# A change to a kernel

A Trainium2 kernel in raw Bass. Each change is traced through the code before it is run; then its result is given, and at the end why.

## The inputs

From the reference program:

~~~python
kernel_name = 'mk_adj_resnorm_d2_adj_r2_c2de1d'
~~~

The reference program's inputs, by name, type and shape:

~~~text
x: float32 [128, 64, 512]
adj: float32 [64, 64]
L0_gnn_W_lang: float32 [512, 512]
L0_gnn_W_grav: float32 [512, 512]
L0_gnn_W_V: float32 [512, 512]
L0_gnn_W_O: float32 [512, 512]
L0_gnn_gate_logit: float32 []
L0_gnn_log_sigma: float32 []
L1_gnn_bias: float32 [512]
~~~

## The kernel

This version passes the check below. Parts that the changes do not touch are left out, as marked.

~~~python
from contextlib import ExitStack
import concourse.bass as bass
from concourse import mybir
GRAPHS, NODES, DIM = 128, 64, 512
PART = 128
TOKENS = GRAPHS * NODES
BLOCK = 512
NB = TOKENS // BLOCK
TPB = BLOCK // PART
DC = DIM // PART
TRI = DC * (DC + 1) // 2
FILLS = 2 * DC + TPB
RING = 4
SQUARE = 32
QUADRANTS = PART // SQUARE
WARM_UP = 8
EPS = 1e-8
LN_EPS = 1e-5
STEPS = ("HI_A HI_B MERGED_A MERGED TURNED SUM_1 SUM_2 SUM_3 SUM_4 SUM_5 SUM_6 SUM_7 SUM DIAG SQ SQ_MAX GRAV_ROWS "
         "SCALE_TURNED COS_ROWS DIST COS A_LANG A_GRAV DEG DEG_MAX DEG_INV FACTOR SCALED K_SUM K_TURNED").split()
ATTN_STEPS = len(STEPS)
(HI_B, MERGED, TURNED, SUM, DIAG, SQ, SQ_MAX, GRAV_ROWS, SCALE_TURNED, COS_ROWS, DIST, COS, A_GRAV, DEG, DEG_MAX,
 DEG_INV, FACTOR, SCALED, K_SUM, K_TURNED) = (STEPS.index(name) + 1 for name in (
     "HI_B MERGED TURNED SUM DIAG SQ SQ_MAX GRAV_ROWS SCALE_TURNED COS_ROWS DIST COS A_GRAV DEG DEG_MAX DEG_INV "
     "FACTOR SCALED K_SUM K_TURNED").split())
def tri(i, j):
    return (i * DC - i * (i - 1) // 2 + (j - i)) * PART
def build(nc, x, xT, adj, w_lang, w_grav, w_v, w_oT, gate, log_sigma, bias, eyes, out):
    fp32, fp32r = mybir.dt.float32, mybir.dt.float32r
    ALU, ACT, AX = mybir.AluOpType, mybir.ActivationFunctionType, mybir.AxisListType
    x_blk = x.rearrange("(s t p) d -> s p t d", t=TPB, p=PART)
    out_blk = out.rearrange("(s t p) d -> s p t d", t=TPB, p=PART)
    with ExitStack() as ctx:
        def sb(name, shape, dt=fp32):
            return ctx.enter_context(nc.sbuf_tensor(name, shape, dt))
        def sem(name):
            return ctx.enter_context(nc.semaphore(name))
        h = sb("h", [PART, TPB, DIM])
        hT = sb("hT", [PART, DC, BLOCK])
        hT_parts = [sb(f"hT_parts{p}", [PART, DC, TPB, 4, NODES], fp32r) for p in range(2)]
        hT_lo = sb("hT_lo", [PART, DC, BLOCK], fp32r)
        UT_parts = sb("UT_parts", [PART, DC, 2, 2, BLOCK], fp32r)
        UT_hi, UT_lo = UT_parts[:, :, 0, :, :], UT_parts[:, :, 1, :, :]
        y_hi = sb("y_hi", [PART, TPB, DIM], fp32r)
        y_lo = sb("y_lo", [PART, TPB, DIM], fp32r)
        U_hi = [sb(f"U_hi{w}", [PART, TRI * PART], fp32r) for w in range(2)]
        U_lo = [sb(f"U_lo{w}", [PART, TRI * PART], fp32r) for w in range(2)]
        MT_hi = sb("MT_hi", [PART, DC, DIM], fp32r)
        MT_lo = sb("MT_lo", [PART, DC, DIM], fp32r)
        P = sb("P", [PART, TPB, 2, NODES])
        turned = sb("turned", [PART, TPB, 2, NODES])
        turned_off = sb("turned_off", [PART, TPB, 2, SQUARE])
        S = sb("S", [PART, 2, TPB, NODES])
        D = sb("D", [PART, 2, TPB, NODES])
        scale_turned = sb("scale_turned", [PART, 2, TPB, SQUARE])
        scale_cols = sb("scale_cols", [PART, 2, TPB, NODES])
        K = sb("K", [PART, TPB, NODES])
        K_turned = sb("K_turned", [PART, TPB, NODES])
        KT = sb("KT", [PART, TPB, PART])
        KT_hi = sb("KT_hi", [PART, TPB, PART], fp32r)
        KT_lo = sb("KT_lo", [PART, TPB, PART], fp32r)
        r = sb("r", [PART, TPB, DIM])
        h1_hi = sb("h1_hi", [PART, TPB, DIM], fp32r)
        h1_lo = sb("h1_lo", [PART, TPB, DIM], fp32r)
        o = sb("o", [PART, TPB, DIM])
        h1_full = h
# ... lines 67 to 70 left out
        W1_lo = sb("W1_lo", [PART, PART], fp32r)
        eye = sb("eye", [PART, NODES])
        adj2 = sb("adj2", [PART, NODES])
        mask = sb("mask", [PART, NODES])
        bias_b = sb("bias_b", [PART, DIM])
        bias_hi = sb("bias_hi", [1, DIM], fp32r)
# ... lines 77 to 86 left out
        minus_half = sb("minus_half", [PART, TPB])
        minus_one = sb("minus_one", [PART, TPB])
        ln_eps = sb("ln_eps", [PART, TPB])
        st = [sb(f"st{n}", [PART, TPB, 6]) for n in range(2)]
        mv = [sb(f"mv{n}", [PART, TPB, 2]) for n in range(2)]
        var_e = [sb(f"var_e{n}", [PART, TPB]) for n in range(2)]
        rstd = [sb(f"rstd{n}", [PART, TPB]) for n in range(2)]
        neg_m = [sb(f"neg_m{n}", [PART, TPB]) for n in range(2)]
        shift = [sb(f"shift{n}", [PART, TPB]) for n in range(2)]
        ring = [ctx.enter_context(nc.psum_tensor(f"ring{b}", [PART, BLOCK], fp32))
                for b in range(RING)]
        tiles = ctx.enter_context(nc.psum_tensor("tiles", [PART, TPB, 2, 2, 2 * NODES], fp32))
        hi_rows = (slice(NODES, PART), slice(0, NODES))
        lo_rows = (slice(0, NODES), slice(NODES, PART))
        P_rows = [P[g * NODES:(g + 1) * NODES, :, :, :].rearrange("p t w n -> p t (w n)") for g in range(2)]
        mix_bank = [tiles[:, t, :, :, :].rearrange("p g v n -> p (g v n)") for t in range(TPB)]
        ky_bank = [mix_bank[TPB - 2 + t % 2] for t in range(TPB)]
        w_loaded = [sem(f"w_loaded{n}") for n in range(4 * DC)]
        small_loaded = sem("small_loaded")
        hT_loaded = sem("hT_loaded")
        h_loaded = sem("h_loaded")
        out_stored = sem("out_stored")
        w_hi_ready = sem("w_hi_ready")
        w_lo_ready = sem("w_lo_ready")
        act_setup = sem("act_setup")
        exps_ready = sem("exps_ready")
        dve_setup = sem("dve_setup")
        pool_setup = sem("pool_setup")
        hT_hi_ready = sem("hT_hi_ready")
        hT_lo_ready = sem("hT_lo_ready")
        hT_lo_side = sem("hT_lo_side")
        proj_filled = sem("proj_filled")
        proj_hi = sem("proj_hi")
        proj_lo = sem("proj_lo")
        gram_filled = sem("gram_filled")
        hi_hi_ready = sem("hi_hi_ready")
        off_ready = sem("off_ready")
        attn_step = sem("attn_step")
        scale_own = sem("scale_own")
        scale_off = sem("scale_off")
        rnorm_ready = sem("rnorm_ready")
        exp_ready = sem("exp_ready")
        kt_diag = sem("kt_diag")
        kt_off = sem("kt_off")
        kt_hi_ready = sem("kt_hi_ready")
        kt_lo_ready = sem("kt_lo_ready")
        ky_filled = sem("ky_filled")
        ky_taken = sem("ky_taken")
        stat = [sem(f"stat{n}") for n in range(2)]
        ln_step = [sem(f"ln_step{n}") for n in range(2)]
        h1_ready = sem("h1_ready")
        h1_lo_ready = sem("h1_lo_ready")
# ... lines 139 to 148 left out
        SMALL_LOADS = 6
# ... lines 150 to 152 left out
        def ge(eng, semaphore, value):
            if not isinstance(value, int) or value > 0:
                eng.wait_ge(semaphore, value)
        def live(s, back):
            return not isinstance(s, int) or 0 <= s - back < NB
        def pipeline(eng, iteration):
            iteration(0, 0)
            iteration(1, 1)
            with eng.Fori(1, NB // 2 - 1) as i:
                iteration(2 * i, 0)
                iteration(2 * i + 1, 1)
            for s in range(NB - 2, NB + 2):
                iteration(s, s % 2)
        def fills_before(s, n):
            late = DC if isinstance(s, int) and s == 0 and n < 2 * DC else 0
            return FILLS * (s + 1) + n - late
        def mirror_square(q):
            m = q ^ 1
            return (turned_off[q * SQUARE:(q + 1) * SQUARE, :, :, :],
                    turned[m * SQUARE:(m + 1) * SQUARE, :, :, q % 2 * SQUARE:(q % 2 + 1) * SQUARE])
        def kt_square(q, m):
            dst = KT[q * SQUARE:(q + 1) * SQUARE, :, m * SQUARE:(m + 1) * SQUARE]
            src = K_turned[m * SQUARE:(m + 1) * SQUARE, :, q % 2 * SQUARE:(q % 2 + 1) * SQUARE]
            return dst, src
        def scale_square(q, m):
            dst = scale_cols[q * SQUARE:(q + 1) * SQUARE, :, :, m % 2 * SQUARE:(m % 2 + 1) * SQUARE]
            return dst, scale_turned[m * SQUARE:(m + 1) * SQUARE, :, :, :]
        def is_last(k):
            return isinstance(k, int) and k == NB - 1
        HALF = TPB // 2
# ... lines 183 to 185 left out
        def _(sp):
            def load_weight(n, w):
                for c in range(DC):
                    if n == 3:
                        sp.wait_ge(w_lo_ready, c + 1)
                    sp.dma_start(w_raw[n][:, c, :], w[c * PART:(c + 1) * PART, :])\
                        .then_inc(w_loaded[n * DC + c], 16)
# ... lines 193 to 198 left out
            for g in range(2):
                sp.dma_start(adj2[g * NODES:(g + 1) * NODES, :], adj).then_inc(small_loaded, 16)
            sp.dma_start(bias_b[:, :], bias.to_broadcast([PART, DIM])).then_inc(small_loaded, 16)
            sp.dma_start(scal[:, 0:1], gate.to_broadcast([PART, 1])).then_inc(small_loaded, 16)
# ... lines 203 to 228 left out
        def _(pe):
            def three_pass(dst, terms, done, start=True, stop=True):
                last = None
                for n, (a_hi, a_lo, b_hi, b_lo) in enumerate(terms):
                    pe.matmul(dst, a_hi, b_hi, start=(start and n == 0), stop=False)
                    pe.matmul(dst, a_hi, b_lo, start=False, stop=False)
                    last = pe.matmul(dst, a_lo, b_hi, start=False, stop=(stop and n == len(terms) - 1))
                if done is not None:
                    last.then_inc(done, 1)
# ... lines 238 to 262 left out
            def value_weights():
                pe.wait_ge(w_lo_ready, 4 * DC)
                for i in range(DC):
                    pe.wait_ge(proj_lo, 4 * DC + i - RING + 1)
                    sl = slice(i * PART, (i + 1) * PART)
                    three_pass(ring[i % RING][:, :],
                               [(y_hi[:, k, sl], y_lo[:, k, sl], h1_hi[:, k, :], h1_lo[:, k, :])
                                for k in range(DC)], proj_filled)
            def project(s, p, w, j):
                n = w * DC + j
                ge(pe, proj_lo, fills_before(s, n) - RING + 1)
                three_pass(ring[n % RING][:, :],
                           [(U_hi[w][:, tri(i, j):tri(i, j) + PART], U_lo[w][:, tri(i, j):tri(i, j) + PART],
                             hT_parts[p][:, i, :, 1:3, :], hT_parts[p][:, i, :, 0:4:3, :])
                            for i in range(j + 1)], proj_filled)
            def value_tile(s, p, t):
                if isinstance(s, int) and s == 0 and t == 0:
                    pe.wait_ge(proj_lo, 5 * DC)
                n = 2 * DC + t
                ge(pe, proj_lo, fills_before(s, n) - RING + 1)
                sl = slice(t * PART, (t + 1) * PART)
                if t == 0:
                    pe.wait_ge(hT_lo_side, 2 * (s + 1))
                three_pass(ring[n % RING][:, :],
                           [(hT_parts[p][:, c, t, 1:3, :].rearrange("p v n -> p (v n)"), hT_lo[:, c, sl],
                             MT_hi[:, c, :], MT_lo[:, c, :])
                            for c in range(DC)], proj_filled)
            def gram_tile(s, p, t):
                if t == 2:
                    ge(pe, ky_taken, TPB * s)
                for g in range(2):
                    nodes = slice(t * PART + g * NODES, t * PART + (g + 1) * NODES)
                    for j in range(DC):
                        if t == 0 and g == 0 and j == 0:
                            pe.wait_ge(proj_lo, fills_before(s, 2 * DC - 1))
                        if t == 0 and g == 0 and j == DC - 1:
                            pe.wait_ge(proj_lo, fills_before(s, 2 * DC - 1) + 1)
                        both = hT_parts[p][:, j, t, 2 * g:2 * g + 2, :].rearrange("p v n -> p (v n)")
                        last = pe.matmul(tiles[:, t, g, :, :], both,
                                         UT_parts[:, j, :, :, nodes], start=(j == 0), stop=(j == DC - 1))
                if t == TPB - 1:
                    last.then_inc(gram_filled, 1)
            def attend_tile(k, t):
                if t == 0:
                    pe.wait_ge(kt_lo_ready, k + 1)
                    if not is_last(k):
                        ge(pe, mix_taken, TPB * k)
                if is_last(k) and t < 2:
                    pe.wait_ge(mix_copied, t + 2)
                if t >= 2:
                    pe.wait_ge(ky_taken, TPB * k + t - 1)
                if is_last(k) and t >= 1:
                    pe.wait_ge(y_lo_pool, t)
                three_pass(ky_bank[t],
                           [(KT_hi[:, t, :], KT_lo[:, t, :], y_hi[:, t, :], y_lo[:, t, :])], ky_filled)
            def mix_tile(k, t):
                if is_last(k):
                    pe.wait_ge(h1_lo_dve, t + 1)
                else:
                    pe.wait_ge(h1_lo_ready, TPB * k + t + 1)
                three_pass(mix_bank[t],
                           [(W1_hi[:, :], W1_lo[:, :], h1_hi[:, t, :], h1_lo[:, t, :])], mix_filled,
                           start=not is_last(k))
            def iteration(s, p):
                cur, prev = live(s, 0), live(s, 1)
                if cur:
                    pe.wait_ge(hT_lo_ready, 2 * (s + 1))
                    for j in range(DC):
# ... lines 331 to 334 left out
                    project(s, p, 1, 3)
                if isinstance(s, int) and s == 0:
                    value_weights()
                    pe.wait_ge(dve_setup, 8)
                if prev:
                    attend_tile(s - 1, 0)
                    attend_tile(s - 1, 1)
                if cur:
                    gram_tile(s, p, 0)
                if prev:
                    attend_tile(s - 1, 2)
                if cur:
                    gram_tile(s, p, 1)
                if prev:
                    attend_tile(s - 1, 3)
                if cur:
                    value_tile(s, p, 0)
                    gram_tile(s, p, 2)
                    gram_tile(s, p, 3)
                if is_last(s):
                    value_tile(s, p, 1)
                    pe.wait_ge(attn_step, ATTN_STEPS * s + MERGED)
                    mix_tile(s - 1, 0)
                    mix_tile(s - 1, 1)
                    value_tile(s, p, 2)
                    mix_tile(s - 1, 2)
                    mix_tile(s - 1, 3)
                    value_tile(s, p, 3)
                elif is_last(s - 1):
                    pe.wait_ge(mix_taken, TPB * (s - 2) + 1)
                    pe.wait_ge(mix_copied, 1)
                    for t in range(TPB):
                        if t >= 2:
                            pe.wait_ge(ky_taken, TPB * (s - 1) + t + 1)
                        pe.matmul(mix_bank[t], ones[:, :], bias_hi[:, :], start=True, stop=False)
                        pe.matmul(mix_bank[t], ones[:, :], bias_lo[:, :], start=False, stop=False)
                    for t in range(TPB):
                        mix_tile(s - 1, t)
                elif cur:
                    value_tile(s, p, 1)
                    value_tile(s, p, 2)
                    if prev:
                        pe.wait_ge(attn_step, ATTN_STEPS * s + MERGED)
                        mix_tile(s - 1, 0)
                        mix_tile(s - 1, 1)
                    value_tile(s, p, 3)
                    if prev:
                        mix_tile(s - 1, 2)
                        mix_tile(s - 1, 3)
            pipeline(pe, iteration)
        @block.scalar
        def _(act):
            def split_weight(n):
                for c in range(DC):
                    act.wait_ge(w_loaded[n * DC + c], 16)
                    act.activation(w_hi[n][:, c, :], w_raw[n][:, c, :], ACT.Copy).then_inc(w_hi_ready, 1)
            def split_hT(k, p):
                act.wait_ge(hT_loaded, 16 * (k + 1))
                act.activation(hT_parts[p][:, :, :, 1:3, :].rearrange("p c t v n -> p c t (v n)"),
                               hT[:, :, :].rearrange("p c (t n) -> p c t n", t=TPB), ACT.Copy)\
                    .then_inc(hT_hi_ready, 1)
            split_weight(0)
# ... lines 397 to 399 left out
            for w in range(2):
# ... lines 401 to 403 left out
                for i in range(DC):
                    act.wait_ge(proj_filled, fill + 1)
                    act.activation(U_hi[w][:, tri(i, i):tri(i, i) + PART], ring[fill % RING][:, 0:PART],
                                   ACT.Copy, scale=0.5).then_inc(act_setup, 1)
                    if i < DC - 1:
                        act.activation(U_hi[w][:, tri(i, i) + PART:tri(i, i) + (DC - i) * PART],
                                       ring[fill % RING][:, PART:DIM - i * PART], ACT.Copy)\
                            .then_inc(act_setup, 1)
                    fill += 1
# ... lines 413 to 415 left out
            def take_hi(s, n, dst):
                act.wait_ge(proj_filled, fills_before(s, n) + 1)
                act.activation(dst, ring[n % RING][:, :], ACT.Copy).then_inc(proj_hi, 1)
            def take_last_y(k, t):
                n = 2 * DC + t
                take_hi(k, n, y_hi[:, t, :])
                act.activation(y_last[:, t, :], ring[n % RING][:, :], ACT.Copy).then_inc(y_copied, 1)
            def norm_tile(n, t, dst, src, done):
                act.activation(dst, src, ACT.Identity, bias=shift[n][:, t:t + 1],
                               scale=rstd[n][:, t:t + 1]).then_inc(done, 1)
            def iteration(s, p):
                cur, prev, prev2 = live(s, 0), live(s, 1), live(s, 2)
                def h1_hi_tile(t):
                    norm_tile(0, t, h1_hi[:, t, :], r[:, t, :], h1_ready)
                def h1_tile(t):
                    if prev:
                        if t == 0:
                            act.wait_ge(ln_step[0], 4 * s)
                        h1_hi_tile(t)
                        norm_tile(0, t, r[:, t, :], r[:, t, :], h1_ready)
                def take_u(n):
                    if cur:
                        take_hi(s, n, UT_hi[:, n % DC, n // DC, :])
                def take_y(t):
                    if cur:
                        take_hi(s, 2 * DC + t, y_hi[:, t, :])
                def out_tile(t):
                    if prev2 and is_last(s - 2):
                        if t % HALF == 0:
                            act.wait_ge(ln_step[1], 4 * (s - 2) + 4 * (t // HALF + 1))
                        if t < TPB - 1:
                            norm_tile(1, t, o_last[:, t, :], mix_bank[t], out_ready)
                    elif prev2:
                        if t == 0:
                            act.wait_ge(ln_step[1], 4 * (s - 1))
                        norm_tile(1, t, o[:, t, :], o[:, t, :], out_ready)
                take_u(0)
                take_u(1)
                take_u(2)
                if prev:
                    act.wait_ge(attn_step, ATTN_STEPS * (s - 1) + K_TURNED)
                    for q in range(QUADRANTS):
                        dst, src = kt_square(q, q)
                        act.activation(dst, src, ACT.Copy).then_inc(kt_diag, 1)
                take_u(3)
                take_u(DC)
                if prev:
                    act.wait_ge(kt_diag, QUADRANTS * s)
                    act.wait_ge(kt_off, QUADRANTS * s)
                    act.activation(KT_hi[:, :, :], KT[:, :, :], ACT.Copy).then_inc(kt_hi_ready, 1)
                if is_last(s - 1):
                    take_last_y(s - 1, TPB - 1)
                if live(s, -1):
                    split_hT(s + 1, 1 - p)
                take_u(DC + 1)
                take_u(DC + 2)
                take_u(DC + 3)
                if cur:
                    act.wait_ge(hT_lo_ready, 2 * (s + 1))
                    ge(act, proj_filled, fills_before(s, 0))
                    for g in range(2):
                        act.activation(hT_lo[:, :, :].rearrange("p c (t g n) -> p c t g n", t=TPB, g=2)[:, :, :, g, :],
                                       hT_parts[p][:, :, :, 3 * g, :].bitcast(fp32), ACT.Copy).then_inc(hT_lo_side, 1)
                out_tile(0)
                out_tile(1)
                out_tile(2)
                out_tile(3)
                if isinstance(s, int) and s == 0:
                    for i in range(DC):
                        act.wait_ge(proj_filled, 4 * DC + i + 1)
                        act.activation(MT_hi[:, i, :], ring[i % RING][:, :], ACT.Copy).then_inc(act_setup, 1)
                def scale_squares():
                    act.wait_ge(attn_step, ATTN_STEPS * s + SCALE_TURNED)
                    for q in range(QUADRANTS):
                        dst, src = scale_square(q, q)
                        act.activation(dst, src, ACT.Copy).then_inc(scale_own, 1)
                def gram_hi():
                    act.wait_ge(gram_filled, s + 1)
                    for g in range(2):
                        act.activation(P_rows[g], tiles[hi_rows[g], :, g, 0, :], ACT.Copy).then_inc(hi_hi_ready, 1)
                def mirror_squares():
                    act.wait_ge(attn_step, ATTN_STEPS * s + TURNED)
                    for q in range(QUADRANTS):
                        dst, src = mirror_square(q)
                        act.activation(dst, src, ACT.Copy).then_inc(off_ready, 1)
                def exponentials():
                    act.wait_ge(attn_step, ATTN_STEPS * s + DIST)
                    act.activation(S[:, 1, :, :], S[:, 1, :, :], ACT.Exp, scale=neg_c[:, 0:1])\
                        .then_inc(exp_ready, 1)
                if is_last(s):
                    take_y(0)
                    gram_hi()
                    h1_tile(0)
                    h1_tile(1)
                    mirror_squares()
                    h1_tile(2)
# ... lines 512 to 515 left out
                    for t in range(1, TPB):
                        act.wait_ge(mix_filled, TPB * (s - 1) + t + 1)
                        act.activation(o[:, t, :], mix_bank[t], ACT.Copy).then_inc(mix_copied, 1)
                        if t < TPB - 1:
                            take_last_y(s, t)
                elif is_last(s - 1):
                    for half in range(2):
                        a, b = half * HALF, half * HALF + 1
# ... lines 524 to 526 left out
                        norm_tile(0, b, r[:, b, :], r[:, b, :], h1_ready)
                elif cur:
                    take_y(0)
                    gram_hi()
# ... lines 531 to 543 left out
        def _(dve):
            def split_weight(n):
                for c in range(DC):
                    dve.wait_ge(w_hi_ready, n * DC + c + 1)
                    dve.tensor_tensor(w_lo[n][:, c, :], w_raw[n][:, c, :], w_hi[n][:, c, :].bitcast(fp32),
                                      ALU.subtract).then_inc(w_lo_ready, 1)
            split_weight(0)
            split_weight(1)
            split_weight(2)
            def small_constants():
# ... lines 554 to 556 left out
                dve.wait_ge(dve_setup, 1)
                dve.tensor_tensor(mask[:, :], adj2[:, :], mask[:, :], ALU.subtract).then_inc(dve_setup, 1)
                dve.tensor_tensor(adj2[:, :], adj2[:, :], adj2[:, :], ALU.mult).then_inc(dve_setup, 1)
                dve.wait_ge(dve_setup, 3)
# ... lines 561 to 564 left out
                for g in range(2):
                    rows = slice(g * NODES, (g + 1) * NODES)
                    dve.tensor_tensor(W1[rows, rows], adj2[rows, :], eye[rows, :],
                                      ALU.add).then_inc(dve_setup, 1)
                dve.wait_ge(dve_setup, 6)
                dve.tensor_tensor(bias_lo[:, :], bias_b[0:1, :], bias_hi[:, :].bitcast(fp32), ALU.subtract)
# ... lines 571 to 575 left out
                dve.tensor_scalar(neg_c[:, :], wtmp[:, 1:2], -0.5, None, ALU.mult).then_inc(dve_setup, 1)
                dve.tensor_scalar(wtmp[:, 2:3], wtmp[:, 0:1], 1.0, None, ALU.add).then_inc(dve_setup, 1)
                dve.wait_ge(dve_setup, 10)
                dve.reciprocal(wtmp[:, 3:4], wtmp[:, 2:3]).then_inc(dve_setup, 1)
# ... lines 580 to 602 left out
            def take_lo(s, n, dst, hi):
                dve.wait_ge(proj_hi, FILLS * s + n + 1)
                dve.tensor_tensor(dst, ring[n % RING][:, :], hi.bitcast(fp32), ALU.subtract)\
                    .then_inc(proj_lo, 1)
            eye_b = eye[:, :].unsqueeze(1).to_broadcast([PART, 2 * TPB, NODES])
            mask_t = mask[:, :].unsqueeze(1).to_broadcast([PART, TPB, NODES])
            def over_cols(v):
                return v.unsqueeze(2).to_broadcast([PART, v.shape[1], NODES])
# ... lines 611 to 615 left out
            def iteration(s, p):
                cur, prev, prev2 = live(s, 0), live(s, 1), live(s, 2)
                def attn(k, step):
                    dve.wait_ge(attn_step, ATTN_STEPS * k + step)
                def take_u(n):
                    if cur:
                        take_lo(s, n, UT_lo[:, n % DC, n // DC, :], UT_hi[:, n % DC, n // DC, :])
                def take_y(t):
                    if cur:
                        take_lo(s, 2 * DC + t, y_lo[:, t, :], y_hi[:, t, :])
                def statistics(n, t, src):
                    dve.bn_stats(st[n][:, t, :], src).then_inc(stat[n], 1)
                def aggregate(n, tiles=range(TPB)):
                    for t in tiles:
                        dve.bn_aggr(mv[n][:, t, :], st[n][:, t, :]).then_inc(stat[n], 1)
                def residual(t):
                    if prev:
                        if t == 0:
                            dve.wait_ge(h_loaded, 16 * s)
                        dve.wait_ge(ky_filled, TPB * (s - 1) + t + 1)
                        dve.tensor_tensor(r[:, t, :], ky_bank[t], h[:, t, :], ALU.add)\
                            .then_inc(ky_taken, 1)
                def residual_statistics(t):
                    if prev:
                        dve.wait_ge(ky_taken, TPB * (s - 1) + t + 1)
                        statistics(0, t, r[:, t, :])
                def add_bias(t):
                    if prev:
                        if t == 0:
                            ge(dve, out_stored, 16 * (s - 1))
                        dve.wait_ge(mix_filled, TPB * (s - 1) + t + 1)
                        dve.tensor_tensor(o[:, t, :], mix_bank[t], bias_b[:, :], ALU.add)\
                            .then_inc(mix_taken, 1)
                def out_statistics(t):
                    if prev:
                        dve.wait_ge(mix_taken, TPB * (s - 1) + t + 1)
                        statistics(1, t, o[:, t, :])
                def attention_weights(k):
                    attn(k, COS)
                    dve.scalar_tensor_tensor(S[:, 0, :, :], S[:, 0, :, :], 0.0, mask_t, ALU.max, ALU.mult)\
                        .then_inc(attn_step, 1)
                    dve.wait_ge(exp_ready, k + 1)
                    dve.scalar_tensor_tensor(S[:, 1, :, :], S[:, 1, :, :], 1.0, mask_t, ALU.min, ALU.mult)\
                        .then_inc(attn_step, 1)
                    attn(k, A_GRAV)
                    dve.reduce_sum(deg_all, S_all, AX.X).then_inc(attn_step, 1)
                    attn(k, DEG)
                    dve.tensor_scalar(deg_all, deg_all, EPS, None, ALU.max).then_inc(attn_step, 1)
                    attn(k, DEG_MAX)
                    dve.reciprocal(deg_all, deg_all).then_inc(attn_step, 1)
                    attn(k, DEG_INV)
                    dve.tensor_tensor(deg_all, deg_all, gain_all, ALU.mult).then_inc(attn_step, 1)
                    attn(k, FACTOR)
                    dve.tensor_tensor(S_all, S_all, over_cols(deg_all), ALU.mult).then_inc(attn_step, 1)
                def turn_weights(k):
                    attn(k, SCALED)
                    dve.tensor_tensor(K[:, :, :], S[:, 0, :, :], S[:, 1, :, :], ALU.add).then_inc(attn_step, 1)
                    attn(k, K_SUM)
                    dve.transpose(K_turned[:, :, :], K[:, :, :]).then_inc(attn_step, 1)
                    attn(k, K_TURNED)
                    for q in range(QUADRANTS):
                        dst, src = kt_square(q, q ^ 1)
                        dve.tensor_copy(dst, src).then_inc(kt_off, 1)
                def halves(n, base, row_statistics):
                    for half in range(2):
                        tiles = range(half * HALF, (half + 1) * HALF)
                        for t in tiles:
                            row_statistics(t)
                        dve.wait_ge(stat[n], base + 2 * HALF * half + HALF)
                        dve.memset(anchor[:, :], 0.0)
                        aggregate(n, tiles)
                def last_h1():
                    def full(t):
                        dve.wait_ge(ln_step[0], 4 * (s - 1) + 4 * (t // HALF + 1))
                        dve.tensor_scalar(h1_full[:, t, :], r[:, t, :], rstd[0][:, t:t + 1],
                                          shift[0][:, t:t + 1], ALU.mult, ALU.add).then_inc(h1_full_dve, 1)
                    def rest(t, src, full_ready, full_count, hi_count):
                        dve.wait_ge(full_ready, full_count)
                        dve.wait_ge(h1_ready, hi_count)
                        dve.tensor_tensor(h1_lo[:, t, :], src[:, t, :], h1_hi[:, t, :].bitcast(fp32),
                                          ALU.subtract).then_inc(h1_lo_dve, 1)
                    full(0)
                    rest(0, h1_full, h1_full_dve, 1, LAST_H1 + 1)
# ... lines 699 to 701 left out
                    rest(3, r, h1_ready, LAST_H1 + 6, LAST_H1 + 6)
                if prev2 and is_last(s - 2):
                    t = TPB - 1
                    dve.wait_ge(ln_step[1], 4 * (s - 2) + 8)
                    dve.tensor_scalar(o_last[:, t, :], mix_bank[t], rstd[1][:, t:t + 1], shift[1][:, t:t + 1],
                                      ALU.mult, ALU.add).then_inc(out_ready_dve, 1)
                def rest_of_out_statistics():
                    for t in range(1, TPB):
                        if is_last(s - 1):
                            dve.wait_ge(mix_biased, t)
                        else:
                            dve.wait_ge(mix_taken, TPB * (s - 2) + t + 1)
                        statistics(1, t, o[:, t, :])
                    dve.wait_ge(stat[1], 2 * TPB * (s - 2) + TPB)
                    dve.memset(anchor[:, :], 0.0)
                    aggregate(1)
                take_u(0)
                if prev and not is_last(s - 1):
                    attention_weights(s - 1)
                take_u(1)
                take_u(2)
                if prev and not is_last(s - 1):
                    turn_weights(s - 1)
                take_u(3)
                take_u(DC)
                if prev:
                    dve.wait_ge(kt_hi_ready, s)
                    dve.tensor_tensor(KT_lo[:, :, :], KT[:, :, :], KT_hi[:, :, :].bitcast(fp32), ALU.subtract)\
                        .then_inc(kt_lo_ready, 1)
                if prev2 and cur:
                    rest_of_out_statistics()
                take_u(DC + 1)
                take_u(DC + 2)
                if is_last(s - 1):
                    rest_of_out_statistics()
                take_u(DC + 3)
                if isinstance(s, int) and s == 0:
                    for i in range(DC):
                        dve.wait_ge(act_setup, setup_taken + i + 1)
                        dve.tensor_tensor(MT_lo[:, i, :], ring[i % RING][:, :],
                                          MT_hi[:, i, :].bitcast(fp32), ALU.subtract).then_inc(proj_lo, 1)
                if prev and is_last(s - 1):
                    def residual_and_statistics(t):
                        residual(t)
                        residual_statistics(t)
                    halves(0, 2 * TPB * (s - 1), residual_and_statistics)
                    last_h1()
                elif prev:
                    residual(0)
                    residual(1)
                    residual_statistics(0)
                    residual_statistics(1)
                    residual(2)
                    residual_statistics(2)
                    residual(3)
                    residual_statistics(3)
                    dve.wait_ge(stat[0], 2 * TPB * (s - 1) + TPB)
                    dve.memset(anchor[:, :], 0.0)
                    aggregate(0)
                def gram():
                    dve.wait_ge(hi_hi_ready, 2 * (s + 1))
                    for g in range(2):
                        dve.tensor_tensor(P_rows[g], tiles[hi_rows[g], :, g, 1, :], P_rows[g], ALU.add)\
                            .then_inc(attn_step, 1)
                    attn(s, HI_B)
                    for g in range(2):
                        dve.tensor_tensor(P_rows[g], tiles[lo_rows[g], :, g, 0, :], P_rows[g], ALU.add)\
                            .then_inc(attn_step, 1)
                    attn(s, MERGED)
                    dve.transpose(turned[:, :, :, :], P[:, :, :, :]).then_inc(attn_step, 1)
                    attn(s, TURNED)
                    for q in range(QUADRANTS):
                        rows, cols = slice(q * SQUARE, (q + 1) * SQUARE), slice(
                            q % 2 * SQUARE, (q % 2 + 1) * SQUARE)
                        dve.tensor_tensor(S[rows, :, :, cols].rearrange("p w t n -> p t w n"),
                                          P[rows, :, :, cols], turned[rows, :, :, cols], ALU.add)\
                            .then_inc(attn_step, 1)
                    if not is_last(s):
                        take_y(1)
                    dve.wait_ge(off_ready, QUADRANTS * (s + 1))
                    for q in range(QUADRANTS):
                        rows, cols = slice(q * SQUARE, (q + 1) * SQUARE), slice(
                            (1 - q % 2) * SQUARE, (2 - q % 2) * SQUARE)
                        dve.tensor_tensor(S[rows, :, :, cols].rearrange("p w t n -> p t w n"),
                                          P[rows, :, :, cols], turned_off[rows, :, :, :], ALU.add)\
                            .then_inc(attn_step, 1)
                    attn(s, SUM)
                    dve.tensor_tensor(D_all, S_all, eye_b, ALU.mult).then_inc(attn_step, 1)
                    attn(s, DIAG)
                    dve.reduce_sum(scale_all, D_all, AX.X).then_inc(attn_step, 1)
                    attn(s, SQ)
                    dve.tensor_scalar(sq_max[:, :], scale[:, 0, :], EPS * EPS, None, ALU.max)\
                        .then_inc(attn_step, 1)
                    dve.scalar_tensor_tensor(S[:, 1, :, :], S[:, 1, :, :], -2.0, over_cols(scale[:, 1, :]),
                                             ALU.mult, ALU.add).then_inc(attn_step, 1)
                def scale_rows():
                    dve.wait_ge(rnorm_ready, s + 1)
                    dve.transpose(scale_turned[:, :, :, :].rearrange("p w t n -> p (w t) n"),
                                  scale_all.unsqueeze(2).to_broadcast([PART, 2 * TPB, SQUARE]))\
                        .then_inc(attn_step, 1)
                    dve.tensor_tensor(S[:, 0, :, :], S[:, 0, :, :], over_cols(scale[:, 0, :]), ALU.mult)\
                        .then_inc(attn_step, 1)
                def scale_columns():
                    attn(s, SCALE_TURNED)
                    for q in range(QUADRANTS):
                        dst, src = scale_square(q, q ^ 1)
                        dve.tensor_copy(dst, src).then_inc(scale_off, 1)
                    dve.wait_ge(scale_off, QUADRANTS * (s + 1))
                    dve.wait_ge(scale_own, QUADRANTS * (s + 1))
                    attn(s, COS_ROWS)
                    dve.tensor_tensor(S[:, 1, :, :], scale_cols[:, 1, :, :], S[:, 1, :, :], ALU.add)\
                        .then_inc(attn_step, 1)
                    dve.tensor_tensor(S[:, 0, :, :], scale_cols[:, 0, :, :], S[:, 0, :, :], ALU.mult)\
                        .then_inc(attn_step, 1)
                if is_last(s):
                    gram()
                    add_bias(0)
# ... lines 819 to 824 left out
                elif is_last(s - 1):
                    def mix_statistics(t):
                        dve.wait_ge(mix_filled, TPB * (s - 1) + t + 1)
                        statistics(1, t, mix_bank[t])
                    halves(1, 2 * TPB * (s - 1), mix_statistics)
                elif cur:
                    take_y(0)
                    gram()
# ... lines 833 to 843 left out
        def _(pool):
            pool.memset(W1[:, :], 0.0).then_inc(pool_setup, 1)
            pool.memset(KT[:, :, :], 0.0).then_inc(pool_setup, 1)
            pool.memset(minus_half[:, :], -0.5).then_inc(pool_setup, 1)
            pool.memset(minus_one[:, :], -1.0).then_inc(pool_setup, 1)
            pool.memset(ln_eps[:, :], LN_EPS).then_inc(pool_setup, 1)
            pool.wait_ge(pool_setup, 5)
            def split_hT(k, p):
                pool.wait_ge(hT_hi_ready, k + 1)
                for g in range(2):
                    pool.tensor_tensor(hT_parts[p][:, :, :, 3 * g, :],
                                       hT[:, :, :].rearrange("p c (t g n) -> p c t g n", t=TPB, g=2)[:, :, :, g, :],
                                       hT_parts[p][:, :, :, 1 + g, :].bitcast(fp32), ALU.subtract)\
                        .then_inc(hT_lo_ready, 1)
            def norm_factors(n, k, tiles=range(TPB), part=0):
                sl = slice(tiles[0], tiles[-1] + 1)
                step = 4 * k + 4 * part
                pool.wait_ge(stat[n], 2 * TPB * k + 2 * len(tiles) * (part + 1))
                pool.tensor_tensor(var_e[n][:, sl], mv[n][:, sl, 1], ln_eps[:, sl], ALU.add)\
                    .then_inc(ln_step[n], 1)
                pool.tensor_tensor(neg_m[n][:, sl], mv[n][:, sl, 0], minus_one[:, sl], ALU.mult)\
                    .then_inc(ln_step[n], 1)
                pool.wait_ge(ln_step[n], step + 2)
                pool.tensor_tensor(rstd[n][:, sl], var_e[n][:, sl], minus_half[:, sl], ALU.pow)\
                    .then_inc(ln_step[n], 1)
                pool.wait_ge(ln_step[n], step + 3)
                pool.tensor_tensor(shift[n][:, sl], neg_m[n][:, sl], rstd[n][:, sl], ALU.mult)\
                    .then_inc(ln_step[n], 1)
            def norm_halves(n, k):
                for half in range(2):
                    norm_factors(n, k, range(half * HALF, (half + 1) * HALF), half)
            def iteration(s, p):
                cur, prev, prev2 = live(s, 0), live(s, 1), live(s, 2)
                def h1_rest(t):
                    if prev and not is_last(s - 1):
                        pool.wait_ge(h1_ready, 2 * (TPB * (s - 1) + t + 1))
                        pool.tensor_tensor(h1_lo[:, t, :], r[:, t, :], h1_hi[:, t, :].bitcast(fp32),
                                           ALU.subtract).then_inc(h1_lo_ready, 1)
                if prev2 and is_last(s - 2):
                    norm_halves(1, s - 2)
                elif prev2:
                    norm_factors(1, s - 2)
                if live(s, -1):
                    split_hT(s + 1, 1 - p)
                if prev and is_last(s - 1):
                    norm_halves(0, s - 1)
                elif prev:
                    norm_factors(0, s - 1)
                def inverse_norms():
                    pool.wait_ge(attn_step, ATTN_STEPS * s + SQ_MAX)
                    pool.tensor_tensor(scale[:, 0, :], sq_max[:, :], minus_half[:, :], ALU.pow)\
                        .then_inc(rnorm_ready, 1)
                h1_rest(0)
                h1_rest(1)
                h1_rest(2)
                h1_rest(3)
                if cur:
                    inverse_norms()
                if is_last(s):
                    for t in range(1, TPB):
                        pool.wait_ge(mix_copied, t)
                        pool.tensor_tensor(o[:, t, :], o[:, t, :], bias_b[:, :], ALU.add)\
                            .then_inc(mix_biased, 1)
                        pool.wait_ge(y_copied, t)
                        pool.tensor_tensor(y_lo[:, t, :], y_last[:, t, :], y_hi[:, t, :].bitcast(fp32),
                                           ALU.subtract).then_inc(y_lo_pool, 1)
            split_hT(0, 0)
            pipeline(pool, iteration)
def kernel(x, adj, L0_gnn_W_lang, L0_gnn_W_grav, L0_gnn_W_V, L0_gnn_W_O, L0_gnn_gate_logit,
           L0_gnn_log_sigma, L1_gnn_bias):
# ... lines 914 to 917 left out
    arrays = {
# ... lines 919 to 927 left out
        "bias": np.ascontiguousarray(L1_gnn_bias).reshape(1, DIM),
        "eyes": np.concatenate([np.eye(NODES, dtype=np.float32)] * (PART // NODES)),
    }
    nc = bacc.Bacc("TRN2", target_bir_lowering=False, num_devices=1)
    aps = {n: nc.dram_tensor(n, a.shape, mybir.dt.from_np(a.dtype), kind="ExternalInput").ap()
           for n, a in arrays.items()}
    aps["out"] = nc.dram_tensor("out", (TOKENS, DIM), mybir.dt.float32, kind="ExternalOutput").ap()
    build(nc, **aps)
    res = run_bass_kernel_spmd(nc, [arrays], core_ids=[0])
    return res.results[0]["out"].reshape(GRAPHS, NODES, DIM)
~~~

## The check

Each version is built for the chip and then run in the instruction-level simulator with its race detector on. The run must end, and the outputs must be finite and agree with the reference within bounds. A version can fail by a data race, a semaphore race, a deadlock, NaN or inf, wrong values, a read of memory that it has not written, or a refusal by the build. The simulator fills memory that was never written with NaN and refuses most reads of bytes that still belong to an earlier tile.

## Change 1, to the kernel above

~~~diff
--- before.py
+++ after.py
@@ -16,12 +16,12 @@
 WARM_UP = 8
 EPS = 1e-8
 LN_EPS = 1e-5
-STEPS = ("HI_A HI_B MERGED_A MERGED TURNED SUM_1 SUM_2 SUM_3 SUM_4 SUM_5 SUM_6 SUM_7 SUM DIAG SQ SQ_MAX GRAV_ROWS "
+STEPS = ("HI_A HI_B TURNED SUM_1 SUM_2 SUM_3 SUM_4 SUM_5 SUM_6 SUM_7 SUM DIAG SQ SQ_MAX GRAV_ROWS "
          "SCALE_TURNED COS_ROWS DIST COS A_LANG A_GRAV DEG DEG_MAX DEG_INV FACTOR SCALED K_SUM K_TURNED").split()
 ATTN_STEPS = len(STEPS)
-(HI_B, MERGED, TURNED, SUM, DIAG, SQ, SQ_MAX, GRAV_ROWS, SCALE_TURNED, COS_ROWS, DIST, COS, A_GRAV, DEG, DEG_MAX,
+(HI_B, TURNED, SUM, DIAG, SQ, SQ_MAX, GRAV_ROWS, SCALE_TURNED, COS_ROWS, DIST, COS, A_GRAV, DEG, DEG_MAX,
  DEG_INV, FACTOR, SCALED, K_SUM, K_TURNED) = (STEPS.index(name) + 1 for name in (
-     "HI_B MERGED TURNED SUM DIAG SQ SQ_MAX GRAV_ROWS SCALE_TURNED COS_ROWS DIST COS A_GRAV DEG DEG_MAX DEG_INV "
+     "HI_B TURNED SUM DIAG SQ SQ_MAX GRAV_ROWS SCALE_TURNED COS_ROWS DIST COS A_GRAV DEG DEG_MAX DEG_INV "
      "FACTOR SCALED K_SUM K_TURNED").split())
 def tri(i, j):
     return (i * DC - i * (i - 1) // 2 + (j - i)) * PART
@@ -48,6 +48,7 @@
         MT_hi = sb("MT_hi", [PART, DC, DIM], fp32r)
         MT_lo = sb("MT_lo", [PART, DC, DIM], fp32r)
         P = sb("P", [PART, TPB, 2, NODES])
+        P_rest = sb("P_rest", [PART, TPB, 2, NODES])
         turned = sb("turned", [PART, TPB, 2, NODES])
         turned_off = sb("turned_off", [PART, TPB, 2, SQUARE])
         S = sb("S", [PART, 2, TPB, NODES])
@@ -99,6 +100,8 @@
         hi_rows = (slice(NODES, PART), slice(0, NODES))
         lo_rows = (slice(0, NODES), slice(NODES, PART))
         P_rows = [P[g * NODES:(g + 1) * NODES, :, :, :].rearrange("p t w n -> p t (w n)") for g in range(2)]
+        P_rest_rows = [P_rest[g * NODES:(g + 1) * NODES, :, :, :].rearrange("p t w n -> p t (w n)")
+                       for g in range(2)]
         mix_bank = [tiles[:, t, :, :, :].rearrange("p g v n -> p (g v n)") for t in range(TPB)]
         ky_bank = [mix_bank[TPB - 2 + t % 2] for t in range(TPB)]
         w_loaded = [sem(f"w_loaded{n}") for n in range(4 * DC)]
@@ -120,6 +123,8 @@
         proj_lo = sem("proj_lo")
         gram_filled = sem("gram_filled")
         hi_hi_ready = sem("hi_hi_ready")
+        lo_hi_ready = sem("lo_hi_ready")
+        merged = sem("merged")
         off_ready = sem("off_ready")
         attn_step = sem("attn_step")
         scale_own = sem("scale_own")
@@ -353,7 +358,8 @@
                     gram_tile(s, p, 3)
                 if is_last(s):
                     value_tile(s, p, 1)
-                    pe.wait_ge(attn_step, ATTN_STEPS * s + MERGED)
+                    pe.wait_ge(attn_step, ATTN_STEPS * s + HI_B)
+                    pe.wait_ge(lo_hi_ready, 2 * (s + 1))
                     mix_tile(s - 1, 0)
                     mix_tile(s - 1, 1)
                     value_tile(s, p, 2)
@@ -374,7 +380,8 @@
                     value_tile(s, p, 1)
                     value_tile(s, p, 2)
                     if prev:
-                        pe.wait_ge(attn_step, ATTN_STEPS * s + MERGED)
+                        pe.wait_ge(attn_step, ATTN_STEPS * s + HI_B)
+                        pe.wait_ge(lo_hi_ready, 2 * (s + 1))
                         mix_tile(s - 1, 0)
                         mix_tile(s - 1, 1)
                     value_tile(s, p, 3)
@@ -452,12 +459,12 @@
                 take_u(0)
                 take_u(1)
                 take_u(2)
+                take_u(3)
                 if prev:
                     act.wait_ge(attn_step, ATTN_STEPS * (s - 1) + K_TURNED)
                     for q in range(QUADRANTS):
                         dst, src = kt_square(q, q)
                         act.activation(dst, src, ACT.Copy).then_inc(kt_diag, 1)
-                take_u(3)
                 take_u(DC)
                 if prev:
                     act.wait_ge(kt_diag, QUADRANTS * s)
@@ -493,6 +500,9 @@
                     act.wait_ge(gram_filled, s + 1)
                     for g in range(2):
                         act.activation(P_rows[g], tiles[hi_rows[g], :, g, 0, :], ACT.Copy).then_inc(hi_hi_ready, 1)
+                    for g in range(2):
+                        act.activation(P_rest_rows[g], tiles[lo_rows[g], :, g, 0, :], ACT.Copy)\
+                            .then_inc(lo_hi_ready, 1)
                 def mirror_squares():
                     act.wait_ge(attn_step, ATTN_STEPS * s + TURNED)
                     for q in range(QUADRANTS):
@@ -716,15 +726,15 @@
                     dve.memset(anchor[:, :], 0.0)
                     aggregate(1)
                 take_u(0)
+                take_u(1)
                 if prev and not is_last(s - 1):
                     attention_weights(s - 1)
-                take_u(1)
                 take_u(2)
                 if prev and not is_last(s - 1):
                     turn_weights(s - 1)
                 take_u(3)
                 take_u(DC)
-                if prev:
+                if is_last(s - 1):
                     dve.wait_ge(kt_hi_ready, s)
                     dve.tensor_tensor(KT_lo[:, :, :], KT[:, :, :], KT_hi[:, :, :].bitcast(fp32), ALU.subtract)\
                         .then_inc(kt_lo_ready, 1)
@@ -760,14 +770,11 @@
                     aggregate(0)
                 def gram():
                     dve.wait_ge(hi_hi_ready, 2 * (s + 1))
+                    dve.wait_ge(lo_hi_ready, 2 * (s + 1))
                     for g in range(2):
                         dve.tensor_tensor(P_rows[g], tiles[hi_rows[g], :, g, 1, :], P_rows[g], ALU.add)\
                             .then_inc(attn_step, 1)
-                    attn(s, HI_B)
-                    for g in range(2):
-                        dve.tensor_tensor(P_rows[g], tiles[lo_rows[g], :, g, 0, :], P_rows[g], ALU.add)\
-                            .then_inc(attn_step, 1)
-                    attn(s, MERGED)
+                    dve.wait_ge(merged, s + 1)
                     dve.transpose(turned[:, :, :, :], P[:, :, :, :]).then_inc(attn_step, 1)
                     attn(s, TURNED)
                     for q in range(QUADRANTS):
@@ -879,6 +886,10 @@
                         pool.wait_ge(h1_ready, 2 * (TPB * (s - 1) + t + 1))
                         pool.tensor_tensor(h1_lo[:, t, :], r[:, t, :], h1_hi[:, t, :].bitcast(fp32),
                                            ALU.subtract).then_inc(h1_lo_ready, 1)
+                if prev and not is_last(s - 1):
+                    pool.wait_ge(kt_hi_ready, s)
+                    pool.tensor_tensor(KT_lo[:, :, :], KT[:, :, :], KT_hi[:, :, :].bitcast(fp32), ALU.subtract)\
+                        .then_inc(kt_lo_ready, 1)
                 if prev2 and is_last(s - 2):
                     norm_halves(1, s - 2)
                 elif prev2:
@@ -893,6 +904,11 @@
                     pool.wait_ge(attn_step, ATTN_STEPS * s + SQ_MAX)
                     pool.tensor_tensor(scale[:, 0, :], sq_max[:, :], minus_half[:, :], ALU.pow)\
                         .then_inc(rnorm_ready, 1)
+                if cur:
+                    pool.wait_ge(attn_step, ATTN_STEPS * s + HI_B)
+                    pool.wait_ge(lo_hi_ready, 2 * (s + 1))
+                    pool.tensor_tensor(P[:, :, :, :], P[:, :, :, :], P_rest[:, :, :, :], ALU.add)\
+                        .then_inc(merged, 1)
                 h1_rest(0)
                 h1_rest(1)
                 h1_rest(2)
~~~

### Trace

1. Diff in order.
 - STEPS drops MERGED_A and MERGED, so ATTN_STEPS goes from 30 to 28.
 - New SBUF `P_rest`, 4*2*64*4 = 2048 bytes per partition, with views `P_rest_rows`.
 - New semaphores `lo_hi_ready` and `merged`.
 - PE: the MERGED wait before the mix tiles becomes HI_B plus `lo_hi_ready`, in two branches.
 - ACT: `take_u(3)` moves ahead of the KT diagonal squares; `gram_hi` gains two copies from `tiles[lo_rows[g], :, g, 0, :]`.
 - DVE: `take_u(1)` moves ahead of `attention_weights`; KT_lo stays only for the last block; `gram` loses two adds and waits on `merged`.
 - Pool: KT_lo for the other blocks at the head of the iteration; the P + P_rest add before `h1_rest`.

2. Count of `attn_step`. Per block DVE now increments 2 (HI_A, HI_B), 1 (TURNED), 4 + 4 (SUM_1 to SUM), then DIAG, SQ, SQ_MAX, GRAV_ROWS, SCALE_TURNED, COS_ROWS, DIST, COS, A_LANG, A_GRAV, DEG, DEG_MAX, DEG_INV, FACTOR, SCALED, K_SUM, K_TURNED: 11 + 17 = 28. That equals the list. HI_B = 2, TURNED = 3, SUM = 11, derived by index, and the printed uses of MERGED are all replaced. Lines 531-543, 819-824 and 833-843 are unseen, so a leftover name there cannot be examined.

3. Values. For g = 0 the stationary operand is parts 0:2, low then high, so rows 0:64 are low-h and 64:128 high-h; for g = 1 it is high then low. `hi_rows` and `lo_rows` match. Old P = hi·U_hi + hi·U_lo + lo·U_hi. New P: ACT writes the first, DVE adds `tiles[hi_rows[g], :, g, 1, :]`, Pool adds P_rest, which is lo·U_hi. The same three terms in the same order. P_rest rows 0:64 and 64:128 are both written, all t and columns, so no unwritten byte is read. The Pool operands are all SBUF fp32 on partitions 0 to 127, which keeps to the Trainium skill's rule that GpSimd cannot touch PSUM.

4. Do the readers of `tiles` collide? ACT now reads the low rows after the high rows. DVE waits `hi_hi_ready` and `lo_hi_ready` at 2*(s+1) before reading v = 1, so ACT and DVE do not overlap in a bank. PE writes `mix_bank` only after HI_B (28s + 2) and `lo_hi_ready` 2(s+1), which cover DVE's and ACT's reads. At s = 0 there is no mix; bank 2 is next written by `attend_tile(0, 0)` at s = 1, after `kt_lo_ready` 1, which follows the whole attention of block 0, and gram(1) is issued after that. In the s = 16 branch the bias matmuls follow s = 15's waits in PE order.

5. Is P safe between engines? DVE's transpose lost `attn(s, HI_B)` and `attn(s, MERGED)`. It waits `merged` s + 1, and Pool increments that only after waiting for 28s + 2 and `lo_hi_ready`. So DVE's writes, Pool's read and write, and the transpose form a chain. The next write of P and P_rest is ACT at s + 1 after `gram_filled` s + 2: PE's gram there needs `proj_lo` and `ky_taken` from DVE instructions issued behind its waits for `merged` and SUM of block s. The bytes are free by then.

6. KT_lo on Pool. Its write at s (block s - 1) waits `kt_hi_ready` s; ACT reaches that after `kt_off` 4s, from DVE instructions behind the `ky_filled` 4(s-1) wait of iteration s - 1, so PE has finished reading the old KT_lo. Removing DVE's own `kt_hi_ready` wait raises a question: can DVE overwrite K_turned or KT while ACT or Pool reads them? `kt_lo_ready` s leads to attend, then `ky_filled`, then DVE's `residual` in iteration s, and DVE's next transpose into K_turned is issued behind that `residual`. ACT's next KT and KT_hi writes wait for K_TURNED and `kt_off` of that later block. Both readers are finished.

7. `kt_lo_ready` now has two incrementing engines. Pool gives increments 1 to 15 (s = 1 to 15, `prev and not is_last(s - 1)`); DVE gives the 16th at s = 16. Could DVE's arrive before Pool's 15th and satisfy PE's wait for 15? DVE at iteration 15 runs `residual`, which waits for `ky_filled` of block 14, and PE fills that only after seeing 15. DVE's increment is issued behind it, so each value has one possible maker. At s = 17 neither branch fires, since live(17, 1) is false and `is_last(16)` is false.

8. Deadlock at Pool's head. At s = 5 Pool waits `kt_hi_ready` 5. ACT needs fills 0 to 4 of block 5, K_TURNED of block 4 and `kt_off`. The fills need `hT_lo_ready` 12, given by Pool's `split_hT(5)` in iteration 4, and PE's earlier mix tiles need `h1_lo_ready` from Pool's iteration 4. ACT's `out_tile` needs norm_factors(1, 3), which Pool runs later in iteration 5, but `out_tile` stands behind KT_hi on ACT. No cycle.

9. Deadlock at `merged`. Pool reaches it after norm_factors(1, s-2), `split_hT(s + 1)` and norm_factors(0, s-1). Those need stat[1] and stat[0] from DVE before `gram`, and ACT's `split_hT` before `gram_hi`. ACT's `h1_tile` needs `ln_step[0]` 4s, given before `merged`. HI_B needs gram tiles, which PE issues before the mix tiles, and h1_rest feeds only the mix. At s = 0, prev is false and Pool goes from `split_hT(1)` to `merged`. At s = 15, ACT issues gram_hi, h1_tile(0), h1_tile(1), then mirror_squares waiting TURNED; `merged` does not wait on any of these.

10. Moved takes. ACT `take_u(3)` waits for fill 3, which needs the ring slot of the previous block's last fill freed; that does not depend on KT. Ring depth 4 lets fills 0 to 3 stand before DVE's `turn_weights`. DVE `take_u(1)` waits only for `proj_hi`. The order of `proj_hi` and `proj_lo` increments is unchanged. Overwriting UT is safe since the fills of block s are queued on PE after gram s - 1, and matmuls complete in program order by the Trainium skill.

11. Space. The named large buffers sum to about 196608 bytes without P_rest; W1 and its two splits, masks, bias rows add about 8448 and P_rest 2048, giving 207104 against about 212800 usable. Lines 67-70 and 77-86 are hidden, so the total cannot be formed; the rest shown there by use is mostly [PART, 1..4] vectors and a `ones` row.

12. Weighing. No printed line leaves an unordered pair, a cycle or a wrong term. The riskiest new access is Pool's in-place add into P, closed by `dve.wait_ge(merged, s + 1)`; next is the two-engine `kt_lo_ready`, closed by the `ky_filled` wait in `residual`. Remaining doubt lies in unseen lines and the space margin. The forecast is a pass.

Verdict before the run: it passes the check (chance of passing: 83 in 100).

### Result

The version passed the check.

## Why change 1 passed

A near version failed with a data race:

~~~text
PsumBankConflict: PSUM bank conflict (core 0): DVE READ(tiles) and the earlier Activation READ(tiles) both use PSUM bank 4, partitions 64-95, and nothing orders them: the earlier instruction is Activation instruction #53 and engine DVE is only synchronized with Activation instructions through #51.
Prior Instruction I-1697 : ACT Activation out=[dt.float32@P_rest_set+32768:[[512, 64], [1, 512]]] in=[dt.float32@tiles_set+131328:[[2048, 64], [512, 4], [1, 128]], 0, 1, 0] func=ActivationFunctionType.Copy  update:S[lo_hi_ready]++1
[cut]
~~~

From that version to this one:

~~~diff
--- before.py
+++ after.py
@@ -771,4 +771,5 @@
                 def gram():
                     dve.wait_ge(hi_hi_ready, 2 * (s + 1))
+                    dve.wait_ge(lo_hi_ready, 2 * (s + 1))
                     for g in range(2):
                         dve.tensor_tensor(P_rows[g], tiles[hi_rows[g], :, g, 1, :], P_rows[g], ALU.add)\
~~~

The easiest place to break was the move of the low-row reads of `tiles` from DVE to ACT. In the old kernel DVE made those reads itself, in its own queue after its `v = 1` reads. Now ACT issues two more copies in `gram_hi` after the two counted by `hi_hi_ready`, and DVE's adds read the same banks. `dve.wait_ge(lo_hi_ready, 2 * (s + 1))` holds DVE until both copies are complete.

The near version lacks only that line. Its message says DVE is synchronized with ACT only through #51, while the other reader is #53, a copy that updates `lo_hi_ready`. Its input offset 131328 is 64 * 2048 + 256: partition 64, `g = 1`, `v = 0`. So it is the second low-row copy; #51 is likely the second high-row copy. The DVE side is likely the `g = 0` add, since `hi_rows[0]` begins at partition 64. They read different columns of bank 4, partitions 64-95.

The deciding rule is in the message and the Trainium skill alike: two engines on one bank and quadrant must be ordered, reads against reads included. Past this point, `merged` orders Pool's in-place add against DVE's transpose.

On a chip. No chip run of this version is shown, and a pass in the simulator leaves that open.

The trace in hindsight. The forecast was right. Step 4 decided it: it asks whether the readers of `tiles` collide and rests on the two semaphore waits before DVE's reads, the second of which is the line the near version lacks. One sentence of step 9 is false: it lists `gram_hi` among the things `merged` does not wait on, but Pool's add waits for `lo_hi_ready`, which `gram_hi` gives, and for HI_B, which needs `hi_hi_ready` from it. No cycle follows, since ACT issues `gram_hi` before `mirror_squares`. The recount agrees: 28 steps, 15 Pool increments of `kt_lo_ready` with the 16th from DVE, `hT_lo_ready` 12, and 207104 bytes for the parts listed. Step 11's "mostly [PART, 1..4] vectors" is a guess about lines left out, where `y_last` and `o_last` may also be defined; step 2 noted that a leftover MERGED could sit unseen. The pass settles both for the build and simulator: the kernel fits and no missing name stopped it. It also found no race or hang in the Pool moves of steps 5 to 9.

To carry over. When a PSUM read moves to another engine, check that every later access by another engine to the same bank and 32-partition quadrant waits for the last new read, even if both only read and touch different columns.
